# A change to a kernel

A Trainium2 kernel in raw Bass. Each change is traced through the code before it is run; then its result is given, and at the end why.

## The inputs

From the reference program:

~~~python
kernel_name = 'mk_xattn_ffn_d1_seqx_r4_d9d9d3'
~~~

The reference program's inputs, by name, type and shape:

~~~text
x: float32 [16, 256, 512]
ctx_2048: float32 [16, 256, 512]
L0_ffn_gate_up_packed: int32 [2816, 64]
L0_ffn_gate_up_scales: float16 [4, 2816]
L0_ffn_down_packed: int32 [512, 176]
L0_ffn_down_scales: float16 [11, 512]
~~~

## The kernel

This version passes the check below. Parts that the changes do not touch are left out, as marked.

~~~python
import concourse.bass as bass
from concourse import mybir
from contextlib import ExitStack
F32 = mybir.dt.float32
F32R = mybir.dt.float32r
F16 = mybir.dt.float16
U32 = mybir.dt.uint32
ALU = mybir.AluOpType
ACT = mybir.ActivationFunctionType
AXIS_X = mybir.AxisListType.X
P = 128
ROWS_PER_BATCH = 256
J = ROWS_PER_BATCH // P
RT = 2 * J
LN_EPS = 1e-5
RMS_EPS = 1e-6
def xattn_ffn_kernel(nc, x, ctx_in, gu_packed, gu_scales, dn_packed, dn_scales, out):
    B, S, D = x.shape
    I = dn_scales.shape[0] * P
    G = D // P
    T = I // P
    WG = P // 8
    MACROS = B // 2
    MACRO_ROWS = RT * P
    x_rows = x.rearrange("b s d -> (b s) d")
    ctx_rows = ctx_in.rearrange("b s d -> (b s) d")
    out_rows = out.rearrange("b s d -> (b s) d")
    GROUP_SUMS = T * 2 * G
    HALF_SUMS = GROUP_SUMS // 2
    GU_CHUNKS = [(0, 4), (4, 8), (8, 11)]
    DN_CHUNKS = [(0, 4), (4, 8), (8, 11)]
    CHUNK_USES = [2 * t0 for t0, _ in GU_CHUNKS] + [2 * T + g0 for g0, _ in DN_CHUNKS]
    CHUNK_WORDS = 2 * 4 * D // 8
    es = ExitStack()
    with es:
        def sb(name, shape, dt):
            return es.enter_context(nc.sbuf_tensor(name, shape, dt))
        def sem(name):
            return es.enter_context(nc.semaphore(name))
        gateupT = sb("gateupT", [P, G, 2, I], F32R)
        with ExitStack() as scratch:
            def tmp(name, shape, dt):
                return scratch.enter_context(nc.sbuf_tensor(name, shape, dt))
# ... lines 44 to 49 left out
        gu_scale = sb("gu_scale", [P, G, 2, T], F32)
# ... lines 51 to 81 left out
        with ExitStack() as scratch:
            def tmp(name, shape, dt):
                return scratch.enter_context(nc.sbuf_tensor(name, shape, dt))
            dn_words = tmp("dn_words", [P, G, I // 8], U32)
            dn_sign_bits = tmp("dn_sign_bits", [P, 2, CHUNK_WORDS], U32)
            dn_planes = tmp("dn_planes", [P, 4, CHUNK_WORDS], U32)
            dn_values = tmp("dn_values", [P, CHUNK_WORDS * 8], F16)
            diag = tmp("diag", [P, 2, G, 4, P], F16)
            gu_scale_rows = tmp("gu_scale_rows", [G * 2 * T, P], F16)
            dn_scale_rows = tmp("dn_scale_rows", [T, D], F16)
        part_a = sb("part_a", [P, 2, MACRO_ROWS], F32)
        part_b = sb("part_b", [P, 2, MACRO_ROWS], F32)
        gate_up = sb("gate_up", [P, 2, MACRO_ROWS], F32)
        tanh_g = sb("tanh_g", [P, MACRO_ROWS], F32)
        h = sb("h", [P, MACRO_ROWS], F32)
        HBUF = 2
        h_hi = sb("h_hi", [P, HBUF, MACRO_ROWS], F32R)
        h_lo = sb("h_lo", [P, HBUF, MACRO_ROWS], F32R)
        x2_cur = sb("x2_cur", [P, RT, D], F32)
        square = sb("square", [P, D], F16)
        def is_first(m):
            return isinstance(m, int) and m == 0
        psD = [es.enter_context(nc.psum_tensor(f"psD{i}", [P, D], F32)) for i in range(RT)]
        psG = [es.enter_context(nc.psum_tensor(f"psG{i}", [P, D], F32)) for i in range(2)]
        psA = [es.enter_context(nc.psum_tensor(f"psA{i}", [P, D], F32)) for i in range(2)]
        turn_banks = [psG[0], psG[1], psA[0], psA[1]]
        def banks(a, b):
            return psG if is_first(a) and b == 1 else psA
# ... lines 110 to 148 left out
        ln2_stats = sem("ln2_stats")
        ln2_aggr = sem("ln2_aggr")
        ln2_var = sem("ln2_var")
        rstd2_done = sem("rstd2_done")
        xn2_done = sem("xn2_done")
        xn2_turned = sem("xn2_turned")
        xT_hi_done = sem("xT_hi_done")
        xT_lo_done = sem("xT_lo_done")
        group_sums = sem("group_sums")
        even_scaled = sem("even_scaled")
        odd_scaled = sem("odd_scaled")
        gate_up_done = sem("gate_up_done")
        tanh_done = sem("tanh_done")
        silu_done = sem("silu_done")
        h_done = sem("h_done")
        h_hi_done = sem("h_hi_done")
        h_lo_done = sem("h_lo_done")
        down_done = sem("down_done")
        squares_done = sem("squares_done")
        mean_sq_done = sem("mean_sq_done")
        inv_rms_done = sem("inv_rms_done")
        final_done = sem("final_done")
        block = es.enter_context(nc.Block())
        def later(count):
            return not isinstance(count, int) or count > 0
        def gu_chunk(c):
            t0, t1 = GU_CHUNKS[c]
            words = gu_words[:, :, :].rearrange("p (k t) w -> p k (t w)", k=2)
            return words[:, :, t0 * 64:t1 * 64], 2, (t1 - t0) * 64
        def dn_chunk(c):
            g0, g1 = DN_CHUNKS[c]
            return dn_words[:, :, g0 * WG:g1 * WG], G, (g1 - g0) * WG
        def planes_of(c):
            return gu_planes[:, c % 2, :, :] if c < len(GU_CHUNKS) else dn_planes[:, :, :]
        def values_of(c):
            return gu_values[:, c % 2, :] if c < len(GU_CHUNKS) else dn_values[:, :]
        def sign_bits_of(c, i):
            return (gu_sign_bits if c < len(GU_CHUNKS) else dn_sign_bits)[:, i % 2, :]
        def last_user(c):
            if c < len(GU_CHUNKS):
                return max(c - 2, -1)
            return c - 1 if c > len(GU_CHUNKS) else -1
        def down_users(m, t):
            before = t - HBUF if t >= HBUF else max(u for u in range(T) if u % HBUF == t % HBUF) - T
            return m * (T * RT) + (before + 1) * RT
        @block.sync
        def _(sp):
            def load_x(a, b):
                sp.dma_start(x_sb[b][:, :, :],
                             x_rows[bass.ds(a * MACRO_ROWS + b * ROWS_PER_BATCH, ROWS_PER_BATCH), :]
                             .rearrange("(j p) d -> p j d", p=P)).then_inc(x_in[b], 16)
            def load_ctx(a, b):
                sp.dma_start(ctx_sb[b][:, :, :],
                             ctx_rows[bass.ds(a * MACRO_ROWS + b * ROWS_PER_BATCH, ROWS_PER_BATCH), :]
                             .rearrange("(j p) d -> p j d", p=P)).then_inc(ctx_loaded[b], 16)
            def store(m):
                sp.wait_ge(final_done, m * RT + RT)
                sp.dma_start(out_rows[bass.ds(m * MACRO_ROWS, MACRO_ROWS), :].rearrange("(r p) d -> p r d", p=P),
                             x2_cur[:, :, :]).then_inc(out_stored, 16)
            def copy_x2(m):
                if later(m * 16):
                    sp.wait_ge(out_stored, m * 16)
                sp.wait_ge(x2_done, m * RT + RT)
                sp.dma_start(x2_cur[:, :, :], x2_new[:, :, :]).then_inc(x2_copied, 16)
            def next_loads(a):
                for b in range(2):
                    sp.wait_ge(x2_done, a * RT + J * (b + 1))
                    load_x(a + 1, b)
                sp.wait_ge(xn2_turned, a * G + G)
                for b in range(2):
                    load_ctx(a + 1, b)
# ... lines 220 to 238 left out
            for rt in range(RT):
                sp.wait_ge(final_done, (MACROS - 1) * RT + rt + 1)
                row = (MACROS - 1) * MACRO_ROWS + rt * P
                sp.dma_start(out_rows[row:row + P, :], x2_cur[:, rt, :]).then_inc(out_stored, 16)
            sp.wait_ge(out_stored, 16 * (MACROS - 1 + RT))
        @block.tensor
        def _(pe):
            def three_passes(bank, stationary, moving, first, last):
                (s_hi, s_lo), (m_hi, m_lo) = stationary, moving
                nc.tensor.matmul(bank, s_hi, m_hi, start=first, stop=False)
                nc.tensor.matmul(bank, s_lo, m_hi, start=False, stop=False)
                return nc.tensor.matmul(bank, s_hi, m_lo, start=False, stop=last)
            def scores(a, b, e):
                q = a * 2 + b
                pe.wait_ge(xn_lo_done, q * J + J)
                pe.wait_ge(ctx_lo_done, q * J + J)
                if e < 2:
                    if b == 0:
                        if later(a * G):
                            pe.wait_ge(xT_lo_done, a * G)
                    elif not is_first(a):
                        pe.wait_ge(x2_done, q * J)
                else:
                    pe.wait_ge(exp_done, q * G + e - 1)
                for j in range(J):
                    last = three_passes(banks(a, b)[e % 2][:, :],
# ... lines 265 to 267 left out
            def turn_ctx(a, b, pair):
                q = a * 2 + b
                pe.wait_ge(exp_done, q * G + 3 + pair)
                for k in range(2):
                    for j in range(J):
                        e = 2 * pair + k
                        last = nc.tensor.transpose(banks(a, b)[pair][:, (k * J + j) * P:(k * J + j + 1) * P],
                                                   ctx_sb[b][:, j, e * P:(e + 1) * P], ident32[:, :])
                last.then_inc(ctx_turned, 1)
            def mix(a, b, j, e):
                q = a * 2 + b
                if e == 0:
                    pe.wait_ge(ctxT_lo_done, q * G + G)
                    pe.wait_ge(exp_lo_done, q * G + G)
                last = three_passes(banks(a, b)[j][:, :],
                                    (ctxT_hi[:, e, j * P:(j + 1) * P], ctxT_lo[:, e, j * P:(j + 1) * P]),
                                    (exp_hi[:, e, :], exp_lo[:, e, :]), e == 0, e == G - 1)
                if e == G - 1:
                    last.then_inc(mix_done, 1)
            def turn_xn2(a):
                pe.wait_ge(xn2_done, a * RT + RT)
                for k in range(G):
                    if k == 0:
                        if later(a * HALF_SUMS):
                            pe.wait_ge(even_scaled, a * HALF_SUMS)
                    if k == 1:
                        if later(a * HALF_SUMS):
                            pe.wait_ge(odd_scaled, a * HALF_SUMS)
                    for rt in range(RT):
                        last = nc.tensor.transpose(turn_banks[k][:, rt * P:(rt + 1) * P],
                                                   ctx_sb[rt // J][:, rt % J, k * P:(k + 1) * P], ident32[:, :])
                    last.then_inc(xn2_turned, 1)
            def group_sum(m, t, n):
                k, g = n // G, n % G
                done = m * HALF_SUMS + (t * 8 + n) // 2
                if later(done):
                    pe.wait_ge(even_scaled if n % 2 == 0 else odd_scaled, done)
                if t == 0 and k == 0:
                    pe.wait_ge(xT_lo_done, m * G + g + 1)
                if is_first(m) and t == 0 and n == 0:
                    pe.wait_ge(gu_copied, 2 * T)
                w = gateupT[:, g, k, t * P:(t + 1) * P]
                nc.tensor.matmul(psG[n % 2][:, :], w, xT_hi[:, g, :], start=True, stop=False)
                nc.tensor.matmul(psG[n % 2][:, :], w, xT_lo[:, g, :], start=False, stop=True).then_inc(group_sums, 1)
            def down(m, t, rt):
                if rt == 0:
                    pe.wait_ge(h_lo_done, m * T + t + 1)
                if t == 0:
                    if later(m * RT - RT + rt + 1):
                        pe.wait_ge(final_done, m * RT - RT + rt + 1)
                if is_first(m) and t == 0 and rt == 0:
                    pe.wait_ge(down_lo_done, T)
                cols = slice(rt * P, (rt + 1) * P)
                three_passes(psD[rt][:, :], (h_hi[:, t % HBUF, cols], h_lo[:, t % HBUF, cols]),
                             (down_hi[:, t, :], down_lo[:, t, :]), t == 0, t == T - 1).then_inc(down_done, 1)
            def turn_weights(c):
                pe.wait_ge(reordered, c + 1)
                if c == 0:
                    pe.wait_ge(scales_ready, 2)
                if c < len(GU_CHUNKS):
                    t0, t1 = GU_CHUNKS[c]
                    for i in range(2 * (t1 - t0)):
                        use = 2 * t0 + i
                        if later(use - RT + 1):
                            pe.wait_ge(gu_copied, use - RT + 1)
                        for g in range(G):
                            last = nc.tensor.matmul(psD[use % RT][:, g * P:(g + 1) * P],
# ... lines 335 to 337 left out
                else:
                    g0, g1 = DN_CHUNKS[c - len(GU_CHUNKS)]
                    pe.wait_ge(diag_made, c - len(GU_CHUNKS) + 1)
                    for g in range(g0, g1):
                        use = 2 * T + g
                        if use - RT < 2 * T:
                            pe.wait_ge(gu_copied, use - RT + 1)
                        else:
                            pe.wait_ge(down_lo_done, g - RT + 1)
                        for o in range(G):
                            at = (o * (g1 - g0) + g - g0) * P
# ... lines 349 to 406 left out
            def ffn(m, attend):
                down_at = {0: (1, 3, 4, 6), 1: (0, 1, 1, 3), 2: (4, 6, 6, 7)}
                others = (1, 3, 5, 7) if attend else (0, 2, 4, 6)
                if attend:
                    down_at[T - 1] = (2, 4, 5, 5)
                for t in range(T):
                    for n in range(2 * G):
                        group_sum(m, t, n)
                        for rt, at in enumerate(down_at.get(t, others)):
                            if n == at and t >= 2:
                                down(m, t - 2, rt)
                            elif n == at and not is_first(m):
                                down(m - 1, T - 2 + t, rt)
                        if attend:
                            attention(m + 1, t, n)
                if attend:
                    turn_xn2(m + 1)
# ... lines 424 to 463 left out
        def _(dve):
            def layer_norm_stats(src, mean_var, var, stats, names, q, scale):
                stats_sem, aggr_sem, var_sem = names
                for j in range(J):
                    nc.vector.bn_stats(stats[:, j, :], src(j)).then_inc(stats_sem, 1)
                dve.wait_ge(stats_sem, q * J + J)
                nc.vector.memset(var, 0.0)
                for j in range(J):
                    nc.vector.bn_aggr(mean_var[:, j, :], stats[:, j, :]).then_inc(aggr_sem, 1)
                dve.wait_ge(aggr_sem, q * J + J)
                nc.vector.tensor_scalar(var, mean_var[:, :, 1], LN_EPS, scale, ALU.add, ALU.mult).then_inc(var_sem, 1)
            def ln1(a, b):
                dve.wait_ge(x_in[b], a * 16 + 16)
                layer_norm_stats(lambda j: x_sb[b][:, j, :], mv1[:, J * b:J * b + J, :], var1[:, J * b:J * b + J],
                                 bn[:, 0, J * b:J * b + J, :], (ln1_stats, ln1_aggr, ln1_var), a * 2 + b, float(D))
            def normalise1(a, b, j):
                q = a * 2 + b
                dve.wait_ge(rstd1_done, q + 1)
                if later(q * G):
                    dve.wait_ge(exp_lo_done, q * G)
                nc.vector.tensor_scalar(work[:, j, :], x_sb[b][:, j, :], mv1[:, J * b + j, 0:1],
                                        rstd1[:, J * b + j:J * b + j + 1],
                                        ALU.subtract, ALU.mult).then_inc(xn_done, 1)
            def maximum(a, b, e):
                q = a * 2 + b
                dve.wait_ge(scores_done, q * G + e + 1)
                nc.vector.tensor_reduce(neg_max[:, e:e + 1], banks(a, b)[e % 2][:, :], AXIS_X, ALU.max,
                                        negate=True).then_inc(max_done, 1)
            def inverse_sums(a, b):
                q = a * 2 + b
                dve.wait_ge(exp_done, q * G + G)
                nc.vector.reciprocal(inv_sum[:, :], exp_sum[:, :]).then_inc(inv_sum_done, 1)
            def split_ctxT(a, b, pair):
                q = a * 2 + b
# ... lines 498 to 503 left out
                for k in range(2):
                    e = 2 * pair + k
                    nc.vector.scalar_tensor_tensor(out=ctxT_lo[:, e, :], in0=banks(a, b)[pair][:, k * 256:(k + 1) * 256],
                                                   scalar=inv_sum[:, e:e + 1], in1=ctxT_hi[:, e, :].bitcast(F32),
                                                   op0=ALU.mult, op1=ALU.subtract).then_inc(ctxT_lo_done, 1)
            def residual(a, b, j):
                q = a * 2 + b
                dve.wait_ge(mix_done, q * J + j + 1)
                if later(a * 16):
                    dve.wait_ge(x2_copied, a * 16)
                nc.vector.tensor_tensor(x2_new[:, J * b + j, :], banks(a, b)[j][:, :], x_sb[b][:, j, :],
                                        ALU.add).then_inc(x2_done, 1)
            def ln2(a, b):
                q = a * 2 + b
                dve.wait_ge(x2_done, q * J + J)
                layer_norm_stats(lambda j: x2_new[:, J * b + j, :], mv2[:, J * b:J * b + J, :],
                                 var2[:, J * b:J * b + J], bn[:, 1, J * b:J * b + J, :],
                                 (ln2_stats, ln2_aggr, ln2_var), q, 1.0)
            def normalise2(a, b, j):
                q = a * 2 + b
                dve.wait_ge(rstd2_done, q + 1)
                rt = J * b + j
                nc.vector.tensor_scalar(ctx_sb[b][:, j, :], x2_new[:, rt, :], mv2[:, rt, 0:1],
                                        rstd2[:, rt:rt + 1], ALU.subtract, ALU.mult).then_inc(xn2_done, 1)
            def split_xT(a):
                for k in range(G):
                    dve.wait_ge(xT_hi_done, a * G + k + 1)
                    nc.vector.tensor_tensor(xT_lo[:, k, :], turn_banks[k][:, :], xT_hi[:, k, :].bitcast(F32),
                                            ALU.subtract).then_inc(xT_lo_done, 1)
            def scale_odd(m, t, n):
                k, g = n // G, n % G
                half = m * HALF_SUMS + (t * 8 + n) // 2
                dve.wait_ge(group_sums, m * GROUP_SUMS + t * 8 + n + 1)
                dve.wait_ge(even_scaled, half + 1)
                part = (part_a if g == 1 else part_b)[:, k, :]
                nc.vector.scalar_tensor_tensor(out=part, in0=psG[1][:, :], scalar=gu_scale[:, g, k, t:t + 1],
                                               in1=part, op0=ALU.mult, op1=ALU.add).then_inc(odd_scaled, 1)
            def silu(m, t):
                dve.wait_ge(tanh_done, m * T + t + 1)
                if later(m * T + t):
                    dve.wait_ge(h_lo_done, m * T + t)
                nc.vector.scalar_tensor_tensor(out=h[:, :], in0=tanh_g[:, :], scalar=1.0, in1=gate_up[:, 0, :],
                                               op0=ALU.add, op1=ALU.mult).then_inc(silu_done, 1)
            def times_up(m, t):
                dve.wait_ge(gate_up_done, m * (2 * T) + 2 * t + 2)
                dve.wait_ge(silu_done, m * T + t + 1)
                nc.vector.tensor_tensor(h[:, :], h[:, :], gate_up[:, 1, :], ALU.mult).then_inc(h_done, 1)
            def mean_squares(m):
                dve.wait_ge(squares_done, m * RT + RT)
                nc.vector.tensor_scalar(mean_sq[:, :], sq_sum[:, :], 1.0 / D, RMS_EPS, ALU.mult,
                                        ALU.add).then_inc(mean_sq_done, 1)
            def last_mean_square(rt):
                dve.wait_ge(squares_done, (MACROS - 1) * RT + rt + 1)
                nc.vector.tensor_scalar(mean_sq[:, rt:rt + 1], sq_sum[:, rt:rt + 1], 1.0 / D, RMS_EPS, ALU.mult,
                                        ALU.add).then_inc(mean_sq_done, 1)
            def finish(m, rt):
                last = isinstance(m, int) and m == MACROS - 1
                dve.wait_ge(inv_rms_done, m + 1 + (rt if last else 0))
                dve.wait_ge(x2_copied, m * 16 + 16)
                nc.vector.scalar_tensor_tensor(out=x2_cur[:, rt, :], in0=psD[rt][:, :], scalar=inv_rms[:, rt:rt + 1],
                                               in1=x2_cur[:, rt, :], op0=ALU.mult, op1=ALU.add).then_inc(final_done, 1)
            def decode(c, i):
                words, a, n = gu_chunk(c) if c < len(GU_CHUNKS) else dn_chunk(c - len(GU_CHUNKS))
                dve.wait_ge(gu_words_in if c < len(GU_CHUNKS) else dn_words_in, 16)
                if later(last_user(c) + 1):
                    dve.wait_ge(reordered, last_user(c) + 1)
                before = 2 * c + i // 2
                if later(before):
                    dve.wait_ge(odd_decoded if i % 2 else even_decoded, before)
                def view(t):
                    return t[:, 0:a * n].rearrange("p (a n) -> p a n", a=a)
# ... lines 575 to 584 left out
            def down_rest(c, k):
                g0, g1 = DN_CHUNKS[c]
                for g in range(g0 + 2 * k, min(g0 + 2 * k + 2, g1)):
                    use = 2 * T + g
                    dve.wait_ge(down_hi_done, g + 1)
                    nc.vector.scalar_tensor_tensor(out=down_lo[:, g, :], in0=psD[use % RT][:, :], scalar=16384.0,
                                                   in1=down_hi[:, g, :].bitcast(F32), op0=ALU.mult,
                                                   op1=ALU.subtract).then_inc(down_lo_done, 1)
            def gate_up_scales():
                dve.wait_ge(scales_turned, 1)
                turned = psD[0][:, 0:G * 2 * T].rearrange("p (g k t) -> p g k t", g=G, k=2)
                for k in range(2):
                    last = nc.vector.tensor_scalar(gu_scale[:, :, k, :], turned[:, :, k, :], 0.5 if k else 1.0, None,
                                                   ALU.mult)
                last.then_inc(scales_ready, 1)
            def down_scales():
                dve.wait_ge(scales_turned, 2)
                nc.vector.tensor_copy(dn_scale[:, :, :].rearrange("p o g -> p (o g)"),
                                      psD[1][:, 0:G * T]).then_inc(scales_ready, 1)
# ... lines 604 to 661 left out
            def output(m, t, n):
                if (t, n) == (1, 7):
                    mean_squares(m)
                elif (t, n) == (2, 1):
                    finish(m, 0)
                elif (t, n) == (2, 3):
                    finish(m, 1)
                    finish(m, 2)
                elif (t, n) == (2, 5):
                    finish(m, 3)
            def ffn(m, attend):
                first = is_first(m)
                for t in range(T):
                    for n in range(1, 2 * G, 2):
                        scale_odd(m, t, n)
                        if n == 1 and t > 0:
                            times_up(m, t - 1)
                        if n == 1 and t == 0 and not first:
                            times_up(m - 1, T - 1)
                        if n == 7:
                            silu(m, t)
                        if not first:
                            output(m - 1, t, n)
                        if attend:
                            attention(m + 1, t, n)
                if attend:
                    split_xT(m + 1)
            ln1(0, 0)
            normalise1(0, 0, 0)
            normalise1(0, 0, 1)
# ... lines 692 to 741 left out
            down_rest(1, 0)
            down_rest(1, 1)
            split_xT(0)
            down_rest(2, 0)
            down_rest(2, 1)
            ffn(0, True)
            with dve.Fori(1, MACROS - 1) as m:
                ffn(m, True)
            ffn(MACROS - 1, False)
            times_up(MACROS - 1, T - 1)
            last_mean_square(0)
            for rt in range(1, RT):
                last_mean_square(rt)
                finish(MACROS - 1, rt - 1)
            finish(MACROS - 1, RT - 1)
        @block.scalar
        def _(act):
            def xn_high(a, b, j):
                q = a * 2 + b
                if later(q * G):
                    act.wait_ge(scores_done, q * G)
                act.wait_ge(xn_done, q * J + j + 1)
                nc.scalar.activation(xn_hi[:, j, :], work[:, j, :], ACT.Copy).then_inc(xn_hi_done, 1)
            def ctx_high(a, b, j):
                q = a * 2 + b
                act.wait_ge(ctx_loaded[b], a * 16 + 16)
                if later(q * G):
                    act.wait_ge(scores_done, q * G)
                nc.scalar.activation(ctx_hi[:, j, :], ctx_sb[b][:, j, :], ACT.Copy).then_inc(ctx_hi_done, 1)
            def exponent(a, b, e):
                q = a * 2 + b
                act.wait_ge(max_done, q * G + e + 1)
                if later(q):
                    act.wait_ge(inv_sum_done, q)
                if e < 2:
                    act.wait_ge(xn_lo_done, q * J + J)
                else:
                    act.wait_ge(exp_lo_done, q * G + e - 1)
                nc.scalar.activation(work[:, e % 2, :], banks(a, b)[e % 2][:, :], ACT.Exp, bias=neg_max[:, e:e + 1],
                                     accum_out=exp_sum[:, e:e + 1]).then_inc(exp_done, 1)
                act.wait_ge(exp_done, q * G + e + 1)
                if later(q * J):
                    act.wait_ge(mix_done, q * J)
                nc.scalar.activation(exp_hi[:, e, :], work[:, e % 2, :], ACT.Copy).then_inc(exp_hi_done, 1)
            def ctxT_high(a, b, pair):
                q = a * 2 + b
                act.wait_ge(ctx_turned, q * 2 + pair + 1)
                if pair == 0:
                    act.wait_ge(inv_sum_done, q + 1)
                    if later(q * J):
                        act.wait_ge(mix_done, q * J)
                for k in range(2):
                    e = 2 * pair + k
                    nc.scalar.activation(ctxT_hi[:, e, :], banks(a, b)[pair][:, k * 256:(k + 1) * 256], ACT.Copy,
                                         scale=inv_sum[:, e:e + 1]).then_inc(ctxT_hi_done, 1)
            def xT_high(a):
                for k in range(G):
                    act.wait_ge(xn2_turned, a * G + k + 1)
                    nc.scalar.activation(xT_hi[:, k, :], turn_banks[k][:, :], ACT.Copy).then_inc(xT_hi_done, 1)
            def scale_even(m, t, n):
                k, g = n // G, n % G
                act.wait_ge(group_sums, m * GROUP_SUMS + t * 8 + n + 1)
                if later(m * (2 * T) + 2 * t + k - 1):
                    act.wait_ge(gate_up_done, m * (2 * T) + 2 * t + k - 1)
                part = (part_a if g == 0 else part_b)[:, k, :]
                nc.scalar.activation(part, psG[0][:, :], ACT.Copy, scale=gu_scale[:, g, k, t:t + 1]).then_inc(even_scaled, 1)
            def tanh(m, t):
                act.wait_ge(gate_up_done, m * (2 * T) + 2 * t + 1)
                if later(m * T + t):
                    act.wait_ge(silu_done, m * T + t)
                nc.scalar.activation(tanh_g[:, :], gate_up[:, 0, :], ACT.Tanh, scale=0.5).then_inc(tanh_done, 1)
            def h_high(m, t):
                act.wait_ge(h_done, m * T + t + 1)
                if later(down_users(m, t)):
                    act.wait_ge(down_done, down_users(m, t))
                nc.scalar.activation(h_hi[:, t % HBUF, :], h[:, :], ACT.Copy).then_inc(h_hi_done, 1)
            def squares(m, rt):
                act.wait_ge(down_done, m * (T * RT) + (T - 1) * RT + rt + 1)
                act.wait_ge(mean_sq_done, m)
                act.wait_ge(squares_done, m * RT + rt)
                nc.scalar.activation(square[:, :], psD[rt][:, :], ACT.Square,
                                     accum_out=sq_sum[:, rt:rt + 1]).then_inc(squares_done, 1)
            def reorder(c):
                n = (gu_chunk(c) if c < len(GU_CHUNKS) else dn_chunk(c - len(GU_CHUNKS)))
                n = n[1] * n[2]
                act.wait_ge(even_decoded, 2 * c + 2)
                act.wait_ge(odd_decoded, 2 * c + 2)
                if later(CHUNK_USES[last_user(c) + 1]):
                    act.wait_ge(weights_turned, CHUNK_USES[last_user(c) + 1])
                nc.scalar.activation(values_of(c)[:, 0:8 * n].rearrange("p (q i) -> p i q", i=4),
                                     planes_of(c)[:, :, 0:n].bitcast(F16), ACT.Copy).then_inc(reordered, 1)
            def copy_weights(c, k):
                if c < len(GU_CHUNKS):
                    t0, t1 = GU_CHUNKS[c]
                    for t in range(t0, t1):
                        use = 2 * t0 + k * (t1 - t0) + t - t0
                        act.wait_ge(weights_turned, use + 1)
                        nc.scalar.activation(gateupT[:, :, k, t * P:(t + 1) * P],
                                             psD[use % RT][:, :].rearrange("p (g o) -> p g o", g=G),
                                             ACT.Copy, scale=16384.0).then_inc(gu_copied, 1)
                else:
                    g0, g1 = DN_CHUNKS[c - len(GU_CHUNKS)]
                    for g in range(g0 + 2 * k, min(g0 + 2 * k + 2, g1)):
                        use = 2 * T + g
                        act.wait_ge(weights_turned, use + 1)
                        nc.scalar.activation(down_hi[:, g, :], psD[use % RT][:, :], ACT.Copy,
                                             scale=16384.0).then_inc(down_hi_done, 1)
            def attention(a, t, n):
                if (t, n) == (0, 2):
# ... lines 851 to 888 left out
            def output(m, t, n):
                if (t, n) == (1, 0):
                    squares(m, 0)
                    squares(m, 1)
                elif (t, n) == (1, 4):
                    squares(m, 2)
                elif (t, n) == (1, 6):
                    squares(m, 3)
            def ffn(m, attend):
                first = is_first(m)
                for t in range(T):
                    for n in range(0, 2 * G, 2):
                        scale_even(m, t, n)
                        if n == 2 and t > 0:
                            h_high(m, t - 1)
                        if n == 2 and t == 0 and not first:
                            h_high(m - 1, T - 1)
                        if n == 6:
                            tanh(m, t)
                        if not first:
                            output(m - 1, t, n)
                        if attend:
                            attention(m + 1, t, n)
                if attend:
                    xT_high(m + 1)
# ... lines 914 to 958 left out
        def _(pool):
            def rstd_1(a, b):
                q = a * 2 + b
                pool.wait_ge(ln1_var, q + 1)
                nc.gpsimd.tensor_tensor(rstd1[:, J * b:J * b + J], var1[:, J * b:J * b + J], minus_half[:, 0:J],
                                        ALU.pow).then_inc(rstd1_done, 1)
            def rstd_2(a, b):
                q = a * 2 + b
                pool.wait_ge(ln2_var, q + 1)
                nc.gpsimd.tensor_tensor(rstd2[:, J * b:J * b + J], var2[:, J * b:J * b + J], minus_half[:, 0:J],
                                        ALU.pow).then_inc(rstd2_done, 1)
            def xn_low(a, b, j):
                q = a * 2 + b
                pool.wait_ge(xn_hi_done, q * J + j + 1)
                nc.gpsimd.tensor_tensor(xn_lo[:, j, :], work[:, j, :], xn_hi[:, j, :].bitcast(F32),
                                        ALU.subtract).then_inc(xn_lo_done, 1)
            def ctx_low(a, b, j):
                q = a * 2 + b
                pool.wait_ge(ctx_hi_done, q * J + j + 1)
                nc.gpsimd.tensor_tensor(ctx_lo[:, j, :], ctx_sb[b][:, j, :], ctx_hi[:, j, :].bitcast(F32),
                                        ALU.subtract).then_inc(ctx_lo_done, 1)
            def exp_low(a, b, e):
                q = a * 2 + b
                pool.wait_ge(exp_hi_done, q * G + e + 1)
                nc.gpsimd.tensor_tensor(exp_lo[:, e, :], work[:, e % 2, :], exp_hi[:, e, :].bitcast(F32),
                                        ALU.subtract).then_inc(exp_lo_done, 1)
            def add_parts(m, t, k):
                pool.wait_ge(odd_scaled, m * HALF_SUMS + t * G + 2 * k + 2)
                if k == 0:
                    if later(m * T + t):
                        pool.wait_ge(silu_done, m * T + t)
                else:
                    if later(m * T + t):
                        pool.wait_ge(h_done, m * T + t)
                nc.gpsimd.tensor_tensor(gate_up[:, k, :], part_a[:, k, :], part_b[:, k, :],
                                        ALU.add).then_inc(gate_up_done, 1)
            def h_low(m, t):
                pool.wait_ge(h_hi_done, m * T + t + 1)
                nc.gpsimd.tensor_tensor(h_lo[:, t % HBUF, :], h[:, :], h_hi[:, t % HBUF, :].bitcast(F32),
                                        ALU.subtract).then_inc(h_lo_done, 1)
            def inverse_rms(m):
                pool.wait_ge(mean_sq_done, m + 1)
                nc.gpsimd.tensor_tensor(inv_rms[:, :], mean_sq[:, :], minus_half[:, :], ALU.pow).then_inc(inv_rms_done, 1)
            def add_signs(c, i):
                words, a, n = gu_chunk(c) if c < len(GU_CHUNKS) else dn_chunk(c - len(GU_CHUNKS))
                pool.wait_ge(bits_masked, 2 * (4 * c + i) + 2)
                plane = planes_of(c)[:, i, 0:a * n]
                nc.gpsimd.tensor_tensor(plane, plane, sign_bits_of(c, i)[:, 0:a * n], ALU.add).then_inc(odd_decoded, 1)
            def last_inverse_rms(rt):
                pool.wait_ge(mean_sq_done, MACROS + rt)
                nc.gpsimd.tensor_tensor(inv_rms[:, rt:rt + 1], mean_sq[:, rt:rt + 1], minus_half[:, rt:rt + 1],
                                        ALU.pow).then_inc(inv_rms_done, 1)
            def diagonals(c):
                g0, g1 = DN_CHUNKS[c]
                pool.wait_ge(scales_ready, 2)
                if later(CHUNK_USES[len(GU_CHUNKS) + c - 1] if c >= 2 else 0):
                    pool.wait_ge(weights_turned, CHUNK_USES[len(GU_CHUNKS) + c - 1] if c >= 2 else 0)
                for o in range(G):
                    last = nc.gpsimd.tensor_tensor(
                        diag[:, c % 2, o, 0:g1 - g0, :], ident16[:, :].unsqueeze(1).broadcast_to([P, g1 - g0, P]),
                        dn_scale[:, o, g0:g1].unsqueeze(2).broadcast_to([P, g1 - g0, P]), ALU.mult)
                last.then_inc(diag_made, 1)
# ... lines 1021 to 1058 left out
                elif (t, n) == (10, 3):
                    rstd_2(a, 1)
            def output(m, t, n):
                if (t, n) == (2, 1):
                    inverse_rms(m)
            def ffn(m, attend):
                first = is_first(m)
                for t in range(T):
                    for n in range(2 * G):
                        if n == 3:
                            add_parts(m, t, 0)
                        if n == 4 and t > 0:
                            h_low(m, t - 1)
                        if n == 4 and t == 0 and not first:
                            h_low(m - 1, T - 1)
                        if n == 7:
                            add_parts(m, t, 1)
                        if not first:
                            output(m - 1, t, n)
                        if attend:
                            attention(m + 1, t, n)
            for ident in (ident32, ident16):
                made = 0 if ident is ident32 else 2
                nc.gpsimd.memset(ident[:, :], 0.0).then_inc(ident_made, 1)
                pool.wait_ge(ident_made, made + 1)
                nc.gpsimd.affine_select(out=ident[:, :], in_=ident[:, :], compare_op=ALU.not_equal, fill=1.0, base=0,
                                        pattern=[[-1, P]], channel_multiplier=1).then_inc(ident_made, 1)
            nc.gpsimd.memset(minus_half[:, :], -0.5).then_inc(ident_made, 1)
            pool.wait_ge(ident_made, 5)
            rstd_1(0, 0)
            xn_low(0, 0, 0)
# ... lines 1090 to 1115 left out
            add_signs(4, 1)
            add_signs(4, 3)
            add_signs(5, 1)
            add_signs(5, 3)
            diagonals(2)
            ffn(0, True)
            with pool.Fori(1, MACROS - 1) as m:
                ffn(m, True)
            ffn(MACROS - 1, False)
            h_low(MACROS - 1, T - 1)
            for rt in range(RT):
                last_inverse_rms(rt)
_INS = ['x', 'ctx_2048', 'L0_ffn_gate_up_packed', 'L0_ffn_gate_up_scales', 'L0_ffn_down_packed', 'L0_ffn_down_scales']
_OUTS = [((16, 256, 512), 'float32')]
def kernel(**inputs):
    import numpy as _np
    import concourse.bacc as _bacc
    from concourse import mybir as _mybir
    from concourse.bass_utils import run_bass_kernel_spmd as _run
    nc = _bacc.Bacc("TRN2", target_bir_lowering=False, num_devices=1)
    arrays, args = {}, []
    for name in _INS:
# ... lines 1138 to 1141 left out
        args.append(nc.dram_tensor(f"in_{name}_dram", a.shape, _mybir.dt.from_np(a.dtype), kind="ExternalInput").ap())
    for i, (shape, dtype) in enumerate(_OUTS):
        dt = _mybir.dt.from_np(_np.dtype(dtype))
        args.append(nc.dram_tensor(f"out_{i}_dram", shape, dt, kind="ExternalOutput").ap())
# ... lines 1146 to 1150 left out
~~~

## The check

Each version is built for the chip and then run in the instruction-level simulator with its race detector on. The run must end, and the outputs must be finite and agree with the reference within bounds. A version can fail by a data race, a semaphore race, a deadlock, NaN or inf, wrong values, a read of memory that it has not written, or a refusal by the build. The simulator fills memory that was never written with NaN and refuses most reads of bytes that still belong to an earlier tile. The race detector takes semaphore waits and drains, with what follows from them, as order. Queue order serves between TensorE's matmuls and transposes, except in the row-tile case below; on another engine it does not order a compute instruction's write after an earlier compute instruction's read, whatever the distance. It also counts as data races, when nothing orders them, two engines on one PSUM bank and 32-partition quadrant, reads included; two matmuls from different row tiles of one tiling mode into one bank and quadrant; and two Pool instructions in which different Q7 cores both read or both write the same 16 partitions, the cores being counted from each operand's start partition. A wait on an engine's compute instruction covers its earlier compute instructions. Most reads of SBUF or PSUM bytes last written under another tensor's name are refused, padding included.

## Change 1, to the kernel above

~~~diff
--- before.py
+++ after.py
@@ -26,7 +26,7 @@
     ctx_rows = ctx_in.rearrange("b s d -> (b s) d")
     out_rows = out.rearrange("b s d -> (b s) d")
     GROUP_SUMS = T * 2 * G
-    HALF_SUMS = GROUP_SUMS // 2
+    REST_SUMS = T * 2 * (G - 1)
     GU_CHUNKS = [(0, 4), (4, 8), (8, 11)]
     DN_CHUNKS = [(0, 4), (4, 8), (8, 11)]
     CHUNK_USES = [2 * t0 for t0, _ in GU_CHUNKS] + [2 * T + g0 for g0, _ in DN_CHUNKS]
@@ -89,8 +89,7 @@
             diag = tmp("diag", [P, 2, G, 4, P], F16)
             gu_scale_rows = tmp("gu_scale_rows", [G * 2 * T, P], F16)
             dn_scale_rows = tmp("dn_scale_rows", [T, D], F16)
-        part_a = sb("part_a", [P, 2, MACRO_ROWS], F32)
-        part_b = sb("part_b", [P, 2, MACRO_ROWS], F32)
+        part = sb("part", [P, 2, MACRO_ROWS], F32)
         gate_up = sb("gate_up", [P, 2, MACRO_ROWS], F32)
         tanh_g = sb("tanh_g", [P, MACRO_ROWS], F32)
         h = sb("h", [P, MACRO_ROWS], F32)
@@ -155,9 +154,8 @@
         xT_hi_done = sem("xT_hi_done")
         xT_lo_done = sem("xT_lo_done")
         group_sums = sem("group_sums")
-        even_scaled = sem("even_scaled")
-        odd_scaled = sem("odd_scaled")
-        gate_up_done = sem("gate_up_done")
+        first_scaled = sem("first_scaled")
+        rest_scaled = sem("rest_scaled")
         tanh_done = sem("tanh_done")
         silu_done = sem("silu_done")
         h_done = sem("h_done")
@@ -188,6 +186,10 @@
             if c < len(GU_CHUNKS):
                 return max(c - 2, -1)
             return c - 1 if c > len(GU_CHUNKS) else -1
+        def firsts(m, t, n):
+            return m * (2 * T) + 2 * t + n // G + 1
+        def rests(m, t, n):
+            return m * REST_SUMS + t * 2 * (G - 1) + (n // G) * (G - 1) + n % G
         def down_users(m, t):
             before = t - HBUF if t >= HBUF else max(u for u in range(T) if u % HBUF == t % HBUF) - T
             return m * (T * RT) + (before + 1) * RT
@@ -287,21 +289,20 @@
             def turn_xn2(a):
                 pe.wait_ge(xn2_done, a * RT + RT)
                 for k in range(G):
-                    if k == 0:
-                        if later(a * HALF_SUMS):
-                            pe.wait_ge(even_scaled, a * HALF_SUMS)
-                    if k == 1:
-                        if later(a * HALF_SUMS):
-                            pe.wait_ge(odd_scaled, a * HALF_SUMS)
+                    if k < 2 and later(a * REST_SUMS):
+                        pe.wait_ge(rest_scaled, rests(a - 1, T - 1, 2 * G - 2 + k))
                     for rt in range(RT):
                         last = nc.tensor.transpose(turn_banks[k][:, rt * P:(rt + 1) * P],
                                                    ctx_sb[rt // J][:, rt % J, k * P:(k + 1) * P], ident32[:, :])
                     last.then_inc(xn2_turned, 1)
             def group_sum(m, t, n):
                 k, g = n // G, n % G
-                done = m * HALF_SUMS + (t * 8 + n) // 2
-                if later(done):
-                    pe.wait_ge(even_scaled if n % 2 == 0 else odd_scaled, done)
+                if n % G == 2:
+                    pe.wait_ge(first_scaled, firsts(m, t, n - 2))
+                elif n >= 2:
+                    pe.wait_ge(rest_scaled, rests(m, t, n - 2))
+                elif t > 0:
+                    pe.wait_ge(rest_scaled, rests(m, t - 1, 2 * G - 2 + n))
                 if t == 0 and k == 0:
                     pe.wait_ge(xT_lo_done, m * G + g + 1)
                 if is_first(m) and t == 0 and n == 0:
@@ -530,24 +531,18 @@
                     dve.wait_ge(xT_hi_done, a * G + k + 1)
                     nc.vector.tensor_tensor(xT_lo[:, k, :], turn_banks[k][:, :], xT_hi[:, k, :].bitcast(F32),
                                             ALU.subtract).then_inc(xT_lo_done, 1)
-            def scale_odd(m, t, n):
+            def scale_rest(m, t, n):
                 k, g = n // G, n % G
-                half = m * HALF_SUMS + (t * 8 + n) // 2
                 dve.wait_ge(group_sums, m * GROUP_SUMS + t * 8 + n + 1)
-                dve.wait_ge(even_scaled, half + 1)
-                part = (part_a if g == 1 else part_b)[:, k, :]
-                nc.vector.scalar_tensor_tensor(out=part, in0=psG[1][:, :], scalar=gu_scale[:, g, k, t:t + 1],
-                                               in1=part, op0=ALU.mult, op1=ALU.add).then_inc(odd_scaled, 1)
-            def silu(m, t):
-                dve.wait_ge(tanh_done, m * T + t + 1)
-                if later(m * T + t):
-                    dve.wait_ge(h_lo_done, m * T + t)
-                nc.vector.scalar_tensor_tensor(out=h[:, :], in0=tanh_g[:, :], scalar=1.0, in1=gate_up[:, 0, :],
-                                               op0=ALU.add, op1=ALU.mult).then_inc(silu_done, 1)
-            def times_up(m, t):
-                dve.wait_ge(gate_up_done, m * (2 * T) + 2 * t + 2)
-                dve.wait_ge(silu_done, m * T + t + 1)
-                nc.vector.tensor_tensor(h[:, :], h[:, :], gate_up[:, 1, :], ALU.mult).then_inc(h_done, 1)
+                if g == 1:
+                    dve.wait_ge(first_scaled, firsts(m, t, n))
+                else:
+                    dve.wait_ge(rest_scaled, rests(m, t, n - 1))
+                if g == G - 1 and later(m * T + t):
+                    dve.wait_ge(h_done if k else silu_done, m * T + t)
+                nc.vector.scalar_tensor_tensor(out=(gate_up if g == G - 1 else part)[:, k, :], in0=psG[n % 2][:, :],
+                                               scalar=gu_scale[:, g, k, t:t + 1], in1=part[:, k, :],
+                                               op0=ALU.mult, op1=ALU.add).then_inc(rest_scaled, 1)
             def mean_squares(m):
                 dve.wait_ge(squares_done, m * RT + RT)
                 nc.vector.tensor_scalar(mean_sq[:, :], sq_sum[:, :], 1.0 / D, RMS_EPS, ALU.mult,
@@ -672,14 +667,9 @@
             def ffn(m, attend):
                 first = is_first(m)
                 for t in range(T):
-                    for n in range(1, 2 * G, 2):
-                        scale_odd(m, t, n)
-                        if n == 1 and t > 0:
-                            times_up(m, t - 1)
-                        if n == 1 and t == 0 and not first:
-                            times_up(m - 1, T - 1)
-                        if n == 7:
-                            silu(m, t)
+                    for n in range(2 * G):
+                        if n % G:
+                            scale_rest(m, t, n)
                         if not first:
                             output(m - 1, t, n)
                         if attend:
@@ -748,7 +738,6 @@
             with dve.Fori(1, MACROS - 1) as m:
                 ffn(m, True)
             ffn(MACROS - 1, False)
-            times_up(MACROS - 1, T - 1)
             last_mean_square(0)
             for rt in range(1, RT):
                 last_mean_square(rt)
@@ -798,15 +787,15 @@
                 for k in range(G):
                     act.wait_ge(xn2_turned, a * G + k + 1)
                     nc.scalar.activation(xT_hi[:, k, :], turn_banks[k][:, :], ACT.Copy).then_inc(xT_hi_done, 1)
-            def scale_even(m, t, n):
-                k, g = n // G, n % G
+            def scale_first(m, t, n):
+                k = n // G
                 act.wait_ge(group_sums, m * GROUP_SUMS + t * 8 + n + 1)
-                if later(m * (2 * T) + 2 * t + k - 1):
-                    act.wait_ge(gate_up_done, m * (2 * T) + 2 * t + k - 1)
-                part = (part_a if g == 0 else part_b)[:, k, :]
-                nc.scalar.activation(part, psG[0][:, :], ACT.Copy, scale=gu_scale[:, g, k, t:t + 1]).then_inc(even_scaled, 1)
+                if later(m * T + t):
+                    act.wait_ge(rest_scaled, rests(m, t, n) - (G - 1) * 2 + G - 1)
+                nc.scalar.activation(part[:, k, :], psG[0][:, :], ACT.Copy,
+                                     scale=gu_scale[:, 0, k, t:t + 1]).then_inc(first_scaled, 1)
             def tanh(m, t):
-                act.wait_ge(gate_up_done, m * (2 * T) + 2 * t + 1)
+                act.wait_ge(rest_scaled, rests(m, t, G - 1))
                 if later(m * T + t):
                     act.wait_ge(silu_done, m * T + t)
                 nc.scalar.activation(tanh_g[:, :], gate_up[:, 0, :], ACT.Tanh, scale=0.5).then_inc(tanh_done, 1)
@@ -898,7 +887,8 @@
                 first = is_first(m)
                 for t in range(T):
                     for n in range(0, 2 * G, 2):
-                        scale_even(m, t, n)
+                        if n % G == 0:
+                            scale_first(m, t, n)
                         if n == 2 and t > 0:
                             h_high(m, t - 1)
                         if n == 2 and t == 0 and not first:
@@ -982,16 +972,16 @@
                 pool.wait_ge(exp_hi_done, q * G + e + 1)
                 nc.gpsimd.tensor_tensor(exp_lo[:, e, :], work[:, e % 2, :], exp_hi[:, e, :].bitcast(F32),
                                         ALU.subtract).then_inc(exp_lo_done, 1)
-            def add_parts(m, t, k):
-                pool.wait_ge(odd_scaled, m * HALF_SUMS + t * G + 2 * k + 2)
-                if k == 0:
-                    if later(m * T + t):
-                        pool.wait_ge(silu_done, m * T + t)
-                else:
-                    if later(m * T + t):
-                        pool.wait_ge(h_done, m * T + t)
-                nc.gpsimd.tensor_tensor(gate_up[:, k, :], part_a[:, k, :], part_b[:, k, :],
-                                        ALU.add).then_inc(gate_up_done, 1)
+            def silu(m, t):
+                pool.wait_ge(tanh_done, m * T + t + 1)
+                if later(m * T + t):
+                    pool.wait_ge(h_lo_done, m * T + t)
+                nc.gpsimd.scalar_tensor_tensor(out=h[:, :], in0=tanh_g[:, :], scalar=1.0, in1=gate_up[:, 0, :],
+                                               op0=ALU.add, op1=ALU.mult).then_inc(silu_done, 1)
+            def times_up(m, t):
+                pool.wait_ge(rest_scaled, rests(m, t, 2 * G - 1))
+                pool.wait_ge(silu_done, m * T + t + 1)
+                nc.gpsimd.tensor_tensor(h[:, :], h[:, :], gate_up[:, 1, :], ALU.mult).then_inc(h_done, 1)
             def h_low(m, t):
                 pool.wait_ge(h_hi_done, m * T + t + 1)
                 nc.gpsimd.tensor_tensor(h_lo[:, t % HBUF, :], h[:, :], h_hi[:, t % HBUF, :].bitcast(F32),
@@ -1065,14 +1055,16 @@
                 first = is_first(m)
                 for t in range(T):
                     for n in range(2 * G):
-                        if n == 3:
-                            add_parts(m, t, 0)
+                        if n == 1 and t > 0:
+                            times_up(m, t - 1)
+                        if n == 1 and t == 0 and not first:
+                            times_up(m - 1, T - 1)
                         if n == 4 and t > 0:
                             h_low(m, t - 1)
                         if n == 4 and t == 0 and not first:
                             h_low(m - 1, T - 1)
-                        if n == 7:
-                            add_parts(m, t, 1)
+                        if n == 5:
+                            silu(m, t)
                         if not first:
                             output(m - 1, t, n)
                         if attend:
@@ -1122,6 +1114,7 @@
             with pool.Fori(1, MACROS - 1) as m:
                 ffn(m, True)
             ffn(MACROS - 1, False)
+            times_up(MACROS - 1, T - 1)
             h_low(MACROS - 1, T - 1)
             for rt in range(RT):
                 last_inverse_rms(rt)
~~~

### Trace

1. The diff, in order.
- `HALF_SUMS` becomes `REST_SUMS = T * 2 * (G - 1)` = 66 (T=11, G=4).
- `part_a`, `part_b` become one `part`, 4096 B per partition; later tensors move down 4096 B.
- `even_scaled`, `odd_scaled`, `gate_up_done` become `first_scaled`, `rest_scaled`.
- Count helpers `firsts`, `rests` are added.
- PE: `turn_xn2` and `group_sum` wait on the new semaphores for psG[0], psG[1].
- DVE: `scale_rest` handles every n with n%4 != 0, in place on `part`, the g=3 sum going to `gate_up`. `silu` and `times_up` leave DVE, and `output` and `attention` are now called for even n too.
- ACT: `scale_first` for n=0 and 4 only; `tanh` waits on `rest_scaled`.
- Pool: `add_parts` goes; `silu` at n=5, `times_up` at the next t's n=1, plus one after the last `ffn`.

2. Counts. `rests(m,t,n)` = 66m + 6t + 3(n//4) + n%4. At m=0, t=0, n=1,2,3,5,6,7 give 1,2,3,4,5,6, exactly the increments once that sum has completed. At m=1, t=5, n=5 it is 66+30+3+1 = 100. The last value is 7·66+66 = 528. `firsts` gives 2t+1 at n=0..3 and 2t+2 at n=4..7, plus 22m. Only DVE raises `rest_scaled` and only ACT raises `first_scaled`, each on one FIFO engine, so no wait can be met by the wrong increment.

3. PE writing psG. n=2 overwrites psG[0], whose n=0 sum ACT reads: wait `firsts(m,t,0)`. n=6 waits `firsts(m,t,4)`. n=3, 4, 5, 7 wait for rests 1, 2, 3, 4, which are the DVE reads of n=1, 2, 3, 5, two sums back in the same bank. At t>0, n=0 waits `rests(m,t-1,6)` and n=1 waits `rests(m,t-1,7)`, both right. At t=0 neither branch waits. Is the bank free there? `pe.wait_ge(xT_lo_done, m * G + g + 1)` follows: g=0 covers `turn_banks[0]`=psG[0] read by `split_xT`, g=1 covers psG[1], and `split_xT` itself waited on `xT_hi_done`. That closes it.

4. `turn_xn2(1)` waits for `rests(0,10,6)` = 60+3+2 = 65 before psG[0], and 66 before psG[1]. ACT's last psG[0] read (t=10, n=4) was already awaited by group_sum n=6. For a=0 there is no wait, as there are no earlier sums. Banks 2 and 3 are not altered.

5. Two readers on one bank at once? ACT reads psG[0] at n=0 and 4 only; DVE reads it at n=2 and 6. Between each pair PE rewrites the bank after waiting for the earlier reader, and the next reader waits on `group_sums`. No overlap is possible.

6. `part`. ACT overwrites `part[:, k]` at t; its last reader is DVE's g=3 of t-1. The wait is `rests(m,t,n) - 6 + 3`: n=0 gives 66m+6t-3 = 6(t-1)+3, n=4 gives 66m+6t = 6(t-1)+6. At m=1, t=0 these are 63 and 66, the k=0 and k=1 ends of macro 0. DVE g=1 then waits on `first_scaled`, g=2 and g=3 on `rests(m,t,n-1)`. The VectorE page of the Trainium skill says its DRAIN does not make a same-engine read-after-write safe; this wait supplies the order.

7. `gate_up`. Slot k=0 is read by `tanh` and `silu`; DVE's g=3 waits `silu_done` ≥ mT+t, meaning silu(t-1), which itself waited for tanh(t-1). Slot k=1 is read by `times_up`; the wait is `h_done` ≥ mT+t. `tanh` waits for `rests(m,t,3)`, the k=0 write; `times_up` for `rests(m,t,7)`, the k=1 write. `silu` gets the k=0 write through `tanh_done`. `tanh_g` is rewritten only after `silu_done` ≥ mT+t.

8. `h` on Pool. silu(t) overwrites `h` after `h_lo_done` ≥ mT+t; h_low(t-1) waited on `h_hi_done`, so ACT's read is covered too. `times_up` waits on `silu_done`; `h_high` waits on `h_done`; `h_low` waits on `h_hi_done`. All operands start at partition 0 and span 128, so each Q7 core meets only its own partitions.

9. Legality. Pool's `scalar_tensor_tensor` takes SBUF `tanh_g`, an immediate and SBUF `gate_up`, with no PSUM operand. The Trainium skill does not say that Pool lacks this instruction; this stays a small doubt. DVE's form has one PSUM input (`psG[n % 2]`), and `part` and the gu_scale pointer are in SBUF.

10. Moved bytes over the scratch. Offsets from the scratch base: dn_words 0–2816, dn_sign_bits to 6912, dn_planes to 15104, dn_values to 23296, diag to 31488. New: part 0–4096, gate_up to 8192, tanh_g to 10240, h to 12288, h_hi to 16384, h_lo to 20480, x2_cur to 28672, square to 29696. x2_cur formerly began at 24576. Can the early copy into x2_cur now strike live dn_values? A down chunk has a·n = 4·64 = 256 words, so `values_of(c)[:, 0:8 * n]` spans 4096 B, 15104–19200, below 20480. It also takes diag 23296–24576 newly. Slot 0 (23296–27392) was already under x2_cur from 24576, and the last PE read there, g=10 with o=3, lies in that old overlap, so the order the passing version has covers the earlier reads as well.

11. Other overlays. The first `part` write is ACT's, after its weight preparation: `reorder` waits for both decode counts, `copy_weights` for `weights_turned`. The ACT prelude is left out, but its order is untouched; DVE's `down_rest(2, 1)` also precedes its ffn. gate_up, tanh_g, h, h_hi and h_lo come later in that same chain.

12. Deadlock? Pool's silu(t) at slot 5 needs ACT's tanh at slot 6, which needs DVE slot 3 and silu(t-1). DVE slot 3 needs silu(t-1), DVE slot 7 needs times_up(t-1) from Pool slot 1, which needs DVE slot 7 of t-1. ACT's h_high(t-1) at slot 2 needs Pool slot 1. Every edge goes back. Output: squares (ACT 1,0 to 1,6), mean_squares (DVE 1,7), inverse_rms (Pool 2,1, after times_up(1)), finish (DVE 2,1): no cycle. At the end, Pool runs times_up(7,10) before h_low(7,10), so `h_high` is fed.

13. DVE's `attention` is now called with even n. Its body is left out; `output` matches only odd n. Whether `attention` has an even branch is not shown, nor are its Pool and ACT slots.

14. Values: the four group sums are added serially instead of in pairs, in fp32, a rounding difference only.

15. Weighing: no printed line leaves a hazard open. The riskiest new access is DVE's g=3 write into `gate_up` beside Pool's readers, closed by `dve.wait_ge(h_done if k else silu_done, m * T + t)`. Residual doubts are Pool's new instruction and the unseen attention slots. The forecast is a pass.

Verdict before the run: it passes the check (chance of passing: 85 in 100).

### Result

The version was refused by the build.

~~~text
ValueError: I-5050: Engine Pool is invalid for TensorScalarPtr instruction. Must be DVE. A scalar_tensor_tensor runs only on the Vector engine (DVE), and the compiler refuses the program. Use nc.vector.scalar_tensor_tensor
  line 948, in xattn_ffn_kernel: @block.gpsimd
  line 1113, in _: ffn(0, True)
  line 1067, in ffn: silu(m, t)
  line 979, in silu: nc.gpsimd.scalar_tensor_tensor(out=h[:, :], in0=tanh_g[:, :], scalar=1.0, in1=gate_up[:, 0, :],
~~~

## Trying a fix

The build refuses `nc.gpsimd.scalar_tensor_tensor` in Pool's `silu`, reached from `ffn(0, True)`: I-5050 says that the TensorScalarPtr instruction is invalid on Pool and must run on DVE. Change 1 set this off by moving `silu` to Pool with the fused instruction unchanged; step 9 had left it as a doubt. No other printed Pool line uses it. The repair has to compute `(tanh_g + 1) * gate_up[:, 0, :]` while `silu` stays on Pool, as the change intends. Pool already runs `tensor_tensor`, and the product equals `tanh_g * gate_up[:, 0, :] + gate_up[:, 0, :]`. The second instruction reads `h` from the first, so it needs a completion wait. That takes its own semaphore, because `silu_done` must still rise once per `t`. Moving `silu` back to DVE would undo part of the change.

~~~diff
--- before.py
+++ after.py
@@ -158,4 +158,5 @@
         rest_scaled = sem("rest_scaled")
         tanh_done = sem("tanh_done")
+        gate_tanh_done = sem("gate_tanh_done")
         silu_done = sem("silu_done")
         h_done = sem("h_done")
@@ -977,6 +978,7 @@
                 if later(m * T + t):
                     pool.wait_ge(h_lo_done, m * T + t)
-                nc.gpsimd.scalar_tensor_tensor(out=h[:, :], in0=tanh_g[:, :], scalar=1.0, in1=gate_up[:, 0, :],
-                                               op0=ALU.add, op1=ALU.mult).then_inc(silu_done, 1)
+                nc.gpsimd.tensor_tensor(h[:, :], tanh_g[:, :], gate_up[:, 0, :], ALU.mult).then_inc(gate_tanh_done, 1)
+                pool.wait_ge(gate_tanh_done, m * T + t + 1)
+                nc.gpsimd.tensor_tensor(h[:, :], h[:, :], gate_up[:, 0, :], ALU.add).then_inc(silu_done, 1)
             def times_up(m, t):
                 pool.wait_ge(rest_scaled, rests(m, t, 2 * G - 1))
~~~

Both Pool instructions are now `tensor_tensor`, a form the passing kernel builds there. `gate_tanh_done` rises once per `t`, so its count is `m * T + t + 1`, and `silu_done` keeps its counts and covers both reads. The semaphore total returns to the passing kernel's. Rounding differs slightly. The main risk is hidden by the refusal: Pool's wait at slot 5 for `tanh` could close a cycle through left-out `attention` slots. A pass is more likely than not. Chance of passing: 76 in 100.

The patched version passed the check.

The pass confirms that the refusal is gone and that no second fault hid behind it for the check; the version was not run on a chip. The patch cures the fault and keeps `silu` on Pool. It gives up the single fused instruction for two and a wait of Pool on itself. "The product equals" holds algebraically, not bit for bit. DVE is the other place, at the cost of that move.

## Why change 1 failed

The deciding rule comes from the build's message: the fused form belongs to the Vector engine, whatever its operands, counts and waits. Before the change `silu` obeyed it, as a call on `nc.vector`, and Pool's own printed arithmetic was plain `tensor_tensor`.

On a chip. The build refuses this version, so no program exists and nothing reaches a chip.

The trace in hindsight. Step 9 reached the deciding line and let it go as a small doubt, after checking memory and operands; step 15 carried the doubt on and still forecast a pass. The passing code gave a warning: in its printed Pool block every arithmetic instruction is a `tensor_tensor`, while every printed `scalar_tensor_tensor` is on `nc.vector`, the old `silu` included. That pattern is evidence, not proof, but the call was the only printed instruction form new to its engine.

Step 11 is loose as well: the waits that it names are printed, but it rests the order of the calls on a left-out prelude. Step 13's last clause is too broad: two `attention` slots are printed, ACT's `(0, 2)` and Pool's `(10, 3)`. Step 12's "Every edge goes back" is false as worded, since the same step has Pool's silu(t) at slot 5 wait for ACT's tanh at slot 6 of the same t, which is a later slot; the printed waits still form no cycle through that edge.

No run tests the ordering steps on the failing version. The patched version keeps those counts and waits, adds one wait on `gate_tanh_done` inside Pool's `silu`, and passed.

To carry over. When a change moves an instruction to another engine, check that the engine accepts that very instruction form, not only its operands and memories. If no printed call on that engine uses the form and nothing else shows that it is permitted, treat a build refusal as a leading forecast.
